# A change to a kernel

A Trainium2 kernel in raw Bass. Each change is traced through the code before it is run; then its result is given, and at the end why.

## The inputs

From the reference program:

~~~python
kernel_name = 'mk_early_fusion_embed_d2_tok_img768_r4_dc90ab'
~~~

The reference program's inputs, by name, type and shape:

~~~text
x: float32 [8, 3, 128, 128]
x_txt: int32 [8, 77]
mask_BS_i2_0: int32 [8, 77]
L0_tok_gamma: float32 [3840]
L0_tok_beta: float32 [3840]
L0_tok_W: float32 [3840, 192]
L0_tok_b: float32 [192]
L0_txt_token_table: float32 [8000, 192]
L0_txt_segm_table: float32 [3, 192]
L0_attn_W_qkv: float32 [192, 576]
L0_attn_W_proj: float32 [192, 192]
L0_attn_b_proj: float32 [192]
L0_attn_gamma: float32 [192]
L0_attn_beta: float32 [192]
L0_attn_random_features: float32 [64, 16]
L0_ffn_router_w: float32 [8, 192]
L0_ffn_w1: float32 [8, 512, 192]
L0_ffn_w2: float32 [8, 192, 512]
L1_attn_W_attn: float32 [192, 576]
L1_attn_W_proj: float32 [192, 192]
L1_ffn_gate_w: float32 [8, 192]
L1_ffn_w1: float32 [8, 512, 192]
L1_ffn_w2: float32 [8, 192, 512]
L1_ffn_w3: float32 [8, 512, 192]
L1_ffn_ws1: float32 [512, 192]
L1_ffn_ws2: float32 [192, 512]
L1_ffn_ws3: float32 [512, 192]
~~~

## The kernel

This version passes the check below. Parts that the changes do not touch are left out, as marked.

~~~python
from contextlib import ExitStack
import numpy as np
import concourse.bass as bass
from concourse import mybir
ALU = mybir.AluOpType
ACT = mybir.ActivationFunctionType
F32 = mybir.dt.float32
BF16 = mybir.dt.bfloat16
I32 = mybir.dt.int32
AX = mybir.AxisListType.X
B, SIDE, PATCH, CH = 8, 128, 16, 3
NP_ = (SIDE // PATCH) ** 2
VOCAB, NSEG = 8000, 3
NS = 77
C = 192
HC = C // 2
NH, DH, M = 12, 16, 64
NE, HID = 8, 512
HT = HID // 128
# ... lines 20 to 22 left out
KP = 128
NJ = -(-NPIX // KP)
# ... lines 25 to 29 left out
NTOK = B * (NP_ + NS)
NT = -(-NTOK // 128)
ROWS = [min(128, NTOK - 128 * t) for t in range(NT)]
OFF = [128 * t for t in range(NT)]
TT = NT - IT
# ... lines 35 to 39 left out
PAIR = 2 * (DH + 1)
NK = NP_ + NS
# ... lines 42 to 50 left out
A1 = dict(q=(0, 4 * NTOK), kT=(4512, 2 * NTOK), vi=(6800, B * 6 * 32), vz=(8336, B * 6 * 96), attT=(12944, 2 * NTOK),
          pT=(15200, 3 * 9 * NS), negm=(17279, 2 * HC), negT=(17471, 2 * 128), rec=(17727, 2 * 128), cst=(17983, 128 + 2 * NS + 32 + 64 + NK))
W1 = (2 * HID, 3 * HID)
ES = (W1[0] + HT * C, W1[1] + HT * C)
# ... lines 55 to 69 stand in the diff
            return ctx.enter_context(nc.sbuf_tensor(name, shape, dt))
        def sem(name):
            return ctx.enter_context(nc.semaphore(name))
        arena = sb("arena", [128, ARENA])
        def at(place):
# ... lines 75 to 82 stand in the diff
        rstd = sb("rstd", [128, 2, NT])
        mhalf = sb("mhalf", [128, NT])
        ident = sb("ident", [128, 128])
        identb = sb("identb", [128, 128], BF16)
        ones = sb("ones", [128, 128])
        ids = sb("ids", [128, 2 * TT], I32)
        idx = sb("idx", [128, 3, 2 * TT], I32)
        gb = sb("gb", [KP, 2, NG, NJ])
        mult = sb("mult", [KP, NJ])
# ... lines 92 to 106 left out
        rt = sb("rt", [128, 6, NT, NE])
        rs = sb("rs", [128, 6, NT])
        run = sb("run", [128, 3, NE])
# ... lines 110 to 129 stand in the diff
        x2_done, fold0, folded, strip_ps, strip_sb, tok_ps, sg_sb, tok_h, text_h = (
            sem(n) for n in ("x2_done", "fold0", "folded", "strip_ps", "strip_sb", "tok_ps", "sg_sb", "tok_h", "text_h"))
        mult_set, var_in, rs_out, mhalf_set = (sem(n) for n in ("mult_set", "var_in", "rs_out", "mhalf_set"))
        xn_ready = [sem(f"xn_ready{k}") for k in range(4)]
        tp_ps, tp_out = sem("tp_ps"), sem("tp_out")
        qk_ps, qk_sq, qk_out = (sem(n) for n in ("qk_ps", "qk_sq", "qk_out"))
        v_ps, v_out, ph_ps, ph_out, kv_ps, kv_top, kv_low = (sem(n) for n in ("v_ps", "v_out", "ph_ps", "ph_out", "kv_ps", "kv_top", "kv_low"))
        den_ps, den_sb, rden_set, bc_ps = (sem(n) for n in ("den_ps", "den_sb", "rden_set", "bc_ps"))
        o0_ps, den_out, att0, y0_ps, y0_out, xnb, yn, hb, h1 = (
            sem(n) for n in ("o0_ps", "den_out", "att0", "y0_ps", "y0_out", "xnb", "yn", "hb", "h1"))
        lg_ps = [sem(f"lg_ps{k}") for k in range(2)]
        rt_in = [sem(f"rt_in{k}") for k in range(2)]
        rt_exp = [sem(f"rt_exp{k}") for k in range(2)]
        masks_set = sem("masks_set")
        imp_in, imp_ps, imp_read = sem("imp_in"), sem("imp_ps"), sem("imp_read")
# ... lines 145 to 152 stand in the diff
            [sem(f"{n}{k}") for k in range(2)] for n in ("xt_ps", "xt_sb", "up_ps", "up_act", "up_sb", "dn_ps", "dn_sb", "added"))
        xt_top, xt_low = sem("xt_top"), sem("xt_low")
        staged = [sem(f"staged{k}") for k in range(2)]
        back = [sem(f"back{t}") for t in range(NT)]
        q1_ps, q1_act, q1_dve, v1_ps, v1_img, v1_txt = (sem(n) for n in ("q1_ps", "q1_act", "q1_dve", "v1_ps", "v1_img", "v1_txt"))
        s_ps, mx_set, nt_ps, nt_sb, st_ps, s_exp, p_mask, o1_ps, att1, y1_ps, h3 = (
            sem(n) for n in ("s_ps", "mx_set", "nt_ps", "nt_sb", "st_ps", "s_exp", "p_mask", "o1_ps", "att1", "y1_ps", "h3"))
        dve_step, pool_step = sem("dve_step"), sem("pool_step")
# ... lines 161 to 189 left out
        own_img = cst[0:HC, 0:128]
        own_txt = cst[0:HC, 128:128 + 2 * NS].rearrange("p (z n) -> p z n", z=2)
        one_img = cst[:, 128 + 2 * NS:160 + 2 * NS]
# ... lines 193 to 200 stand in the diff
        ys = at(MB["ys"]).rearrange("p (z n) -> p z n", z=2)
        yback = at(MB["back"]).rearrange("p (k t n) -> p k t n", k=2, t=NT)
        shT = at(MB["sh"]).rearrange("p (s i n) -> p s i n", s=3, i=HT)
        sa = at(MB["sa"]).rearrange("p (s n) -> p s n", s=2)
        wsh1 = [wsh[0:HC, q * 2 * HID:(q + 1) * 2 * HID].rearrange("p (c n) -> p c n", c=2) for q in range(2)]
        wsh2 = wsh[:, 4 * HID:].rearrange("p (i n) -> p i n", i=HT)
        Xs, Ys = (d["Xs0"], d["Xs1"]), d["Ys"]
        LAST = NSLOT - 1
        ws = [at(MB[f"ws{k}"]).rearrange("p (z n) -> p z n", z=2) for k in range(2)]
        PIPE0, PAIRS = 2, (NSLOT - 5) // 2
        NEED = [sum(BOFF[b] < OFF[t] + ROWS[t] for b in range(NB)) for t in range(NT)]
        UNITS = [(t, None, h) for t in range(IT) for h in range(2)] + [(None, b, h) for b in range(B) for h in range(2)]
        IMG_UNITS = 2 * IT
# ... lines 214 to 223 left out
        NORMED = 6
# ... lines 225 to 242 left out
        TILES = list(range(NT))
        BC_BANK = (7, 6, 7)
        def kv_blocks(t, z):
            rows = slice(64 * z, 64 * z + 64)
            src = PS[rows, 6 + t % 2, 0:12 * PAIR].rearrange("p (r b z e) -> p r b z e", r=6, b=2, z=2)[:, :, :, z, :]
            return src[:, :, :, 0:DH], src[:, :, :, DH:DH + 1]
        block = ctx.enter_context(nc.Block())
        @block.sync
        def _(sp):
            def load_expert(k, e, dst=None):
# ... lines 253 to 274 stand in the diff
                for t in TILES:
                    P = ROWS[t]
                    sp.dma_start(yback[0:P, :, t, :], rows[t, 0:P]).then_inc(back[t], 16)
            sp.dma_start(ids[:], d["ids"]).then_inc(ld_ids, 16)
            sp.dma_start(gb[:], d["gb"]).then_inc(ld_tokc, 16)
            sp.dma_start(mult[:], d["mult"]).then_inc(ld_tokc, 16)
            sp.dma_start(tokb[:], d["tokb"]).then_inc(ld_tokc, 16)
            for c in range(NCH):
                js = slice(JC * c, JC * c + JC)
                sp.dma_start(xT[:, js, :], d["xT"][:, js, :]).then_inc(ld_x[c], 16)
                sp.dma_start(wt[:, c], d["wt"][:, c]).then_inc(ld_w[c], 16)
            for buf, name in ((ident[:], "ident"), (pos, "pos")):
                sp.dma_start(buf, d[name]).then_inc(ld_const, 16)
            for buf, name in ((wqkv, "wqkv"), (bd, "bd"), (nbd, "nbd"), (wproj0, "wproj0"), (rows3, "rows3")):
                sp.dma_start(buf[:], d[name]).then_inc(ld_a0, 16)
# ... lines 290 to 303 stand in the diff
            for e in range(4, NE):
                load_expert(0, e)
            sp.wait_ge(ph_ps, NB)
            sp.dma_start(at(A0["sel"]), d["sel"]).then_inc(ld_a0, 16)
            sp.wait_ge(ph_ps, len(PHI))
            for e in (2, 3):
                load_expert(0, e)
            sp.wait_ge(kv_ps, IT)
            load_expert(0, 0)
# ... lines 313 to 322 stand in the diff
            for t in TILES:
                sp.wait_ge(added[1], 2 * (t - t % 3) + 3 + t % 3 + 1)
                sp.dma_start(out[OFF[t]:OFF[t] + ROWS[t], :], H[0:ROWS[t], t, :]).then_inc(stored, 16)
            sp.wait_ge(stored, 16 * NT)
        @block.gpsimd
        def _(pool):
            steps = [0]
            def step(ins):
                steps[0] += 1
                ins.then_inc(pool_step, 1)
                pool.wait_ge(pool_step, steps[0])
# ... lines 334 to 341 left out
            pool.memset(ones[:], 1.0).then_inc(ones_set, 1)
# ... lines 343 to 345 left out
            for b in range(TT):
                P = ROWS[IT + b]
                pool.indirect_dma_start(out=H[0:P, IT + b, :], out_offset=None, in_=d["table"],
                                        in_offset=bass.IndirectOffsetOnAxis(ap=idx[0:P, 2, b:b + 1], axis=0)).then_inc(gathered, 16)
                pool.indirect_dma_start(out=seg[0:P, b, :], out_offset=None, in_=d["segt"],
                                        in_offset=bass.IndirectOffsetOnAxis(ap=idx[0:P, 2, TT + b:TT + b + 1], axis=0)).then_inc(gathered, 16)
# ... lines 352 to 367 left out
            for n, t in enumerate(TILES_TF):
                P = ROWS[t]
                pool.wait_ge(tp_ps, TP_XN0 + n + 1)
                pool.tensor_tensor(out=xn[0:P, t, :], in0=xn[0:P, t, :], in1=rows3[0:P, 0, :], op=ALU.add).then_inc(xnb, 1)
                pool.tensor_tensor(out=H[0:P, t, :], in0=H[0:P, t, :], in1=rows3[0:P, 2, :], op=ALU.add).then_inc(hb, 1)
            pool.wait_ge(ph_ps, len(PHI))
# ... lines 374 to 408 stand in the diff
            for _, _, tiles in CHUNK:
                rsqrt_tiles(tiles)
            pool.wait_ge(ld_a1, 64)
            pool.tensor_copy(identb[:], ident[:]).then_inc(masks_set, 1)
            pool.tensor_copy(cmask[:], cmaskf[:]).then_inc(masks_set, 1)
            for u in range(AFTER_UNITS):
# ... lines 415 to 417 left out
                if u < IMG_UNITS:
                    for z in range(2):
                        p = pT[64 * z:64 * z + 64, u % 3, 0:384].rearrange("p (x n) -> p x n", x=6)
                        done = pool.affine_select(out=p, in_=p, pattern=[[0, 6], [1, NP_]], base=0, channel_multiplier=-1,
                                                  compare_op=ALU.is_ge, fill=0.0)
                        if z == 0:
                            step(done)
                    done.then_inc(p_mask, 1)
                else:
                    p = pT[0:NS, u % 3, 3 * NS:9 * NS].rearrange("p (x n) -> p x n", x=6)
                    pool.affine_select(out=p, in_=p, pattern=[[0, 6], [1, NS]], base=0, channel_multiplier=-1,
                                       compare_op=ALU.is_ge, fill=0.0).then_inc(p_mask, 1)
# ... lines 430 to 436 stand in the diff
            A = nc.scalar.activation
            def tp_evac(n, t, dst, bank=None):
                off, P = t if isinstance(t, tuple) else (OFF[t], ROWS[t])
                act.wait_ge(tp_ps, n + 1)
                A(dst[:, :, off:off + P], PS[0:HC, 6 + n % 2 if bank is None else bank, 0:256].rearrange("p (h n) -> p h n", h=2)[:, :, 0:P],
                  ACT.Copy).then_inc(tp_out, 1)
            act.wait_ge(ld_tokc, 48)
            A(weff[:, :, C:C + 1], mult[:].unsqueeze(2), ACT.Copy).then_inc(mult_set, 1)
            for c in range(NCH):
                js = slice(JC * c, JC * c + JC)
                act.wait_ge(ld_x[c], 16)
                A(x2[:, js, :], xT[:, js, :], ACT.Square).then_inc(x2_done, 1)
                act.wait_ge(ld_w[c], 16)
                for jj in range(JC):
                    j = JC * c + jj
                    A(weff[:, j, 0:C], wt[:, c, 0, jj, :], ACT.Copy, scale=gb[:, 0, 0, j:j + 1]).then_inc(fold0, 1)
            act.wait_ge(strip_ps, 1)
            A(x2sum, PS[:, 5, :], ACT.Copy).then_inc(strip_sb, 1)
            act.wait_ge(strip_ps, 2)
            A(wsum.rearrange("p (u n) -> p u n", u=2), PS[:, 6:8, 0:C], ACT.Copy).then_inc(strip_sb, 1)
            act.wait_ge(tok_ps, 2)
            A(sgbw[:], PS[:, 4, 0:2 * C], ACT.Copy).then_inc(sg_sb, 1)
            for n, t in enumerate(TILES_TF[:TT]):
                tp_evac(TP_XN0 + n, t, xnT)
            def squared(n):
                (off, N, _), s, h = QK[n]
                if n < QTEXT:
                    act.wait_ge(qk_ps, n + 1)
                    src = PS[0:HC, QK_BANK[n], 0:N]
                    A(qkT[s][:, h, off:off + N], src, ACT.Copy).then_inc(qk_out, 1)
# ... lines 467 to 469 left out
                A(sq[s][:, h, off:off + N], src, ACT.Square).then_inc(qk_sq, 1)
            def values(n):
                t = BTILES[n]
                act.wait_ge(v_ps, n + 1)
                if t >= IT:
                    A(v0[0:NS, t - IT, :, 0:DH], PS[0:NS, 6 + n % 2, 0:C].rearrange("p (h e) -> p h e", h=NH),
                      ACT.Copy).then_inc(v_out, 1)
                else:
                    for bb in range(2):
                        rows = slice(64 * bb, 64 * bb + 64)
                        A(v0i[rows, t, :, bb, :, 0:DH], PS[rows, 6 + n % 2, 0:C].rearrange("p (r z e) -> p r z e", r=6, z=2),
                          ACT.Copy).then_inc(v_out, 1)
# ... lines 482 to 510 left out
            for t in range(IT):
                act.wait_ge(kv_ps, t + 1)
                num, ksum = kv_blocks(t, 1)
                rows = slice(64, 128)
                A(kvn[rows, 2 * t:2 * t + 2, :, DH:2 * DH].rearrange("p b r c -> p r b c"), num, ACT.Copy).then_inc(kv_low, 1)
                A(kvd[rows, 2 * t:2 * t + 2, :, 11:12].rearrange("p b r c -> p r b c"), ksum, ACT.Copy).then_inc(kv_low, 1)
            act.wait_ge(den_ps, 1)
            A(rden[:, 0, :], PS[:, 6, 0:2 * NK], ACT.Copy, bias=float(M) * 1e-6).then_inc(den_sb, 1)
            for s, (_, places, w) in enumerate(SPANS):
                N = len(places) * w
                act.wait_ge(bc_ps, s + 1)
                A(den[:, s, 0, 0:N], PS[:, BC_BANK[s], 0:N], ACT.Copy).then_inc(den_out, 1)
                A(den[0:64, s, 1, 0:N], PS[64:128, 3 + s, 0:N], ACT.Copy).then_inc(den_out, 1)
            def turned_rows(k, j, z):
                act.wait_ge(xt_ps[k], j + 1)
                if not isinstance(j, int) or j >= 2:
                    act.wait_ge(up_ps[k], j - 1)
                if k == 0:
                    A(xsT[0:HC, z, :, :], PS[0:HC, 6 + z, 0:256].rearrange("p (c n) -> p c n", c=2), ACT.Copy).then_inc(xt_sb[k], 1)
                else:
                    A(xsT[:, z, 0, :], PS[:, 6 + z, 0:128], ACT.Copy).then_inc(xt_top, 1)
                    for half in range(2):
                        A(xsT[64 * half:64 * half + 64, z, 1, :], PS[0:64, 6 + z, 128:256], ACT.Copy).then_inc((xt_low, xt_sb[k])[half], 1)
            def activate(k, j, z):
# ... lines 535 to 537 left out
                A(hact[:, z, :], PS[:, 2 * z, :], ACT.Silu).then_inc(up_act[k], 1)
            def result(k, j, z, round_):
                act.wait_ge(dn_ps[k], j + 1)
                if round_ is not None:
                    act.wait_ge(ys_out[k][z], 16 * round_)
                A(ys[:, z, :], PS[:, 4 + z, 0:C], ACT.Copy).then_inc(dn_sb[k], 1)
            def slots(k):
# ... lines 545 to 557 left out
                for s in range(PIPE0 + 2 * PAIRS, NSLOT):
                    if s + 1 <= LAST:
                        activate(k, s + 1, (s + 1) % 2)
                    if s + 2 <= LAST:
                        turned_rows(k, s + 2, s % 2)
                    result(k, s, s % 2, s // 2)
# ... lines 564 to 572 stand in the diff
                for t in TILES[done:need]:
                    tp_evac(TP_XN2 + t, t, xnT)
                done = need
                if c == 0:
                    for h in range(2):
                        act.wait_ge(q1_ps, h + 1)
                        for z in range(2):
                            A(qm[:, z, h, 0:N], PS[0:HC, h, 0:N], ACT.Copy, scale=qmask[:, z:z + 1]).then_inc(q1_act, 1)
            act.wait_ge(v_ones1, 2)
            def turned_max(u):
# ... lines 583 to 586 left out
                A(negT[:, u % 2, 0:P], PS[0:HC, 2, 384:384 + P], ACT.Copy).then_inc(nt_sb, 1)
            def probs(u):
# ... lines 589 to 591 left out
                if u < IMG_UNITS:
                    A(pT[:, u % 3, 0:384].rearrange("p (i n) -> p i n", i=3), PS[:, 3:6, 0:128], ACT.Exp).then_inc(s_exp, 1)
                else:
                    A(pT[:, u % 3, 0:3 * NS].rearrange("p (i n) -> p i n", i=3), PS[:, 3:6, 0:NS], ACT.Exp).then_inc(s_exp, 1)
                    A(pT[0:NS, u % 3, 3 * NS:9 * NS].rearrange("p (i n) -> p i n", i=3), PS[0:NS, 3:6, NS:3 * NS],
                      ACT.Exp).then_inc(s_exp, 1)
            for b in range(B):
                act.wait_ge(v1_ps, 2 * b + 1)
                for z in range(2):
                    rows = slice(64 * z, 64 * z + 64)
                    A(vi[rows, b, :, DH * z:DH * z + DH], PS[rows, 4 + 2 * (b % 2), 0:HC].rearrange("p (r e) -> p r e", e=DH),
                      ACT.Copy).then_inc(v1_img, 1)
                if 2 * b == MAX0_TURNED:
                    turned_max(0)
            for u in range(STEPS):
                if 1 <= u < AFTER_UNITS:
                    turned_max(u)
                if u in QK1_AT and QK1_AT[u][1] == 0:
# ... lines 610 to 612 left out
                    for z in range(2):
                        A(qm[:, z, h, off:off + N], PS[0:HC, spare_bank(u), 0:N], ACT.Copy, scale=qmask[:, z:z + 1]).then_inc(q1_act, 1)
# ... lines 615 to 618 left out
            def shared(n):
                N = CHUNK[n // HT][1]
                act.wait_ge(u_ps, n + 1)
                if n >= 2:
                    act.wait_ge(g_out, n - 1)
                A(sa[:, n % 2, 0:N], PS[:, 2 * (n % 2), 0:N], ACT.Silu).then_inc(u_act, 1)
            shared(0)
# ... lines 626 to 632 stand in the diff
        def _(dve):
            V = nc.vector
            steps, norms = [0], [0]
            def step(ins):
                steps[0] += 1
                ins.then_inc(dve_step, 1)
                dve.wait_ge(dve_step, steps[0])
# ... lines 640 to 649 left out
            def ln_power(tiles):
                P, t0, n = ROWS[tiles[0]], tiles[0], len(tiles)
                dve.wait_ge(dve_step, steps[0])
                V.tensor_scalar(rstd[0:P, 0, t0:t0 + n], mv[0:P, t0:t0 + n, 1], EPS, None, ALU.add).then_inc(var_in, 1)
# ... lines 654 to 656 left out
            def tile_scale(tiles, src, done):
                P = ROWS[tiles[0]]
                for t in tiles:
                    V.tensor_scalar(xn[0:P, t, :], src[0:P, t, :], mv[0:P, t, 0:1], rstd[0:P, 1, t:t + 1],
                                    ALU.subtract, ALU.mult).then_inc(done, 1)
# ... lines 662 to 674 left out
            for k, size in enumerate((VOCAB, NSEG)):
# ... lines 676 to 678 left out
                V.tensor_scalar(idx[:, 2, own], idx[:, 1, own], 0.0, float(size - 1), ALU.max, ALU.min).then_inc(idx_set, 1)
# ... lines 680 to 720 left out
            for t in range(IT):
                dve.wait_ge(kv_ps, t + 1)
                num, ksum = kv_blocks(t, 0)
                rows = slice(0, 64)
# ... lines 725 to 787 left out
            def route_softmax(k):
# ... lines 789 to 794 left out
                V.tensor_tensor(out=rt[:, 0], in0=lg[:], in1=bc(rs[:, 0, :]), op=ALU.subtract).then_inc(rt_in[k], 1)
# ... lines 796 to 798 left out
                if k == 0:
                    V.tensor_tensor(out=rt[:, 1], in0=rt[:, 0], in1=bc(rs[:, 2, :]), op=ALU.mult).then_inc(imp_in, 1)
# ... lines 801 to 803 left out
            def route_pick(k):
# ... lines 805 to 814 left out
                V.tensor_tensor(out=rt[:, 4], in0=rt[:, 2], in1=rt[:, 3], op=ALU.add).then_inc(sel_in[k], 1)
# ... lines 816 to 818 left out
            def route_place(k):
# ... lines 820 to 823 left out
                c0 = NE * NT + NE
# ... lines 825 to 830 left out
                step(V.tensor_tensor(out=cnt[:, 2, :], in0=cnt[:, 1, :], in1=cnt[:, 0, :], op=ALU.subtract))
                step(V.scalar_tensor_tensor(out=by_expert(cnt[:, 3, :]), in0=tiles_of[:, 2, :].unsqueeze(2).broadcast_to([128, NE, NT]),
                                            scalar=float(CAP), in1=by_expert(cnt[:, 2, :]), op0=ALU.mult, op1=ALU.add))
                step(V.tensor_tensor(out=rt[:, 0], in0=PS[:, 7, 0:NE * NT].rearrange("p (t e) -> p t e", t=NT),
                                     in1=cnt[:, 3, :].rearrange("p (e t) -> p t e", e=NE), op=ALU.add))
# ... lines 836 to 852 stand in the diff
                    V.tensor_reduce(out=run[:, 0, :], in_=PS[:, 5, 0:NT * NE].rearrange("p (t e) -> p e t", t=NT),
                                    axis=AX, op=ALU.add).then_inc(imp_read, 1)
                    dve.wait_ge(imp_read, 1)
                    step(V.tensor_scalar(run[:, 1, :], run[:, 0, :], 1.0, 0.1, ALU.subtract, ALU.mult))
                    step(V.tensor_scalar(run[:, 2, :], run[:, 1, :], 1.0, 0.01, ALU.add, ALU.add))
# ... lines 858 to 867 left out
                for c in range(2):
                    step(V.tensor_tensor(out=cw[:, c, :], in0=cw[:, c, :], in1=rs[:, 5, :], op=ALU.mult))
            def stage(k, j, z):
                if not isinstance(j, int) or j >= 2:
                    dve.wait_ge(up_ps[k], j - 1)
# ... lines 873 to 879 stand in the diff
                V.tensor_tensor(out=hact[:, z, :], in0=hact[:, z, :], in1=PS[:, 2 * z + 1, :], op=ALU.mult).then_inc(up_sb[k], 1)
            def slots(k):
                for s in range(PIPE0):
# ... lines 883 to 896 left out
            def combine(k, tiles):
                for c in range(2):
                    for n, t in enumerate(tiles):
# ... lines 900 to 904 left out
                        V.scalar_tensor_tensor(out=H[0:P, t, :], in0=yback[0:P, c, t, :], scalar=cw[0:P, c, t:t + 1],
                                               in1=H[0:P, t, :], op0=ALU.mult, op1=ALU.add).then_inc(added[k], 1)
            def combine_and_wait(t):
                for _, _, tiles in CHUNK:
                    if t == tiles[0]:
                        combine(0, tiles)
                    if t in tiles:
# ... lines 912 to 927 stand in the diff
            def keys(c, h, bank):
                dve.wait_ge(q1_ps, 4 * c + 2 + h + 1)
                bs, ks = (slice(0, B), slice(0, NP_)) if c == 0 else (slice(4 * c - 4, 4 * c), slice(NP_, NK))
                dst = kT1[:, h, :].rearrange("p (b n) -> p b n", b=B)[:, bs, ks]
                V.tensor_copy(dst, PS[0:HC, bank, 0:CHUNK1[c][1]].rearrange("p (b n) -> p b n", n=ks.stop - ks.start)).then_inc(q1_dve, 1)
# ... lines 933 to 942 left out
            def divide(u):
# ... lines 944 to 949 left out
                V.tensor_tensor(out=attT1[:, h, off:off + N], in0=PS[0:HC, weigh_bank(u), 0:N], in1=rec[:, u % 2, 0:N],
                                op=ALU.mult).then_inc(att1, 1)
# ... lines 952 to 960 left out
            for u in range(STEPS):
# ... lines 962 to 967 left out
                if u in PROJECT_AT:
# ... lines 969 to 971 left out
                    V.tensor_tensor(out=H[0:P, t, :], in0=PS[0:P, spare_bank(u), 0:C], in1=H[0:P, t, :], op=ALU.add).then_inc(h3, 1)
# ... lines 973 to 984 left out
            def gate_shared(s, first=0, count=HT):
                N = CHUNK[s][1]
                for n in range(HT * s + first, HT * s + first + count):
                    dve.wait_ge(u_act, n + 1)
                    V.tensor_tensor(out=shT[:, s, n % HT, 0:N], in0=sa[:, n % 2, 0:N], in1=PS[:, 2 * (n % 2) + 1, 0:N],
                                    op=ALU.mult).then_inc(g_out, 1)
            def add_shared(s):
                for t in CHUNK[s][2]:
# ... lines 993 to 1007 stand in the diff
            gate_shared(2)
            add_shared(1)
# ... lines 1010 to 1017 left out
        def _(pe):
# ... lines 1019 to 1069 left out
            def keep_busy(bank, count):
                for _ in range(count):
                    mm(PS[:, bank, :], ident[:], wsh[:, 4 * HID:4 * HID + 512], start=True, stop=True, skip_group_check=True)
# ... lines 1073 to 1096 left out
            def feature(n):
# ... lines 1098 to 1100 left out
                for h in range(2) if kind == "k" else (r // 2,) if kind == "qt" else (r,):
                    for x, w, first in ((qkT, bd, True), (sq, nbd, False)):
                        for i in range(3):
                            rows, bank = slice(32 * i, 32 * i + 32), 3 * (n % 2) + i
# ... lines 1105 to 1133 left out
            for t in range(IT):
# ... lines 1135 to 1139 left out
                for r in range(6):
                    f, c0 = r * 128, 2 * PAIR * r
# ... lines 1142 to 1200 left out
            def logits(k, base, turned):
# ... lines 1202 to 1211 left out
                for t in TILES[turned:]:
                    pe.wait_ge(xn_ready[1 + 2 * k], t + 1)
# ... lines 1214 to 1217 left out
            def summed(bank, col, rows, src, last_sem):
                P, m = ROWS[-1], (NT - 1) * NE
                mm(PS[:, bank, col:col + m], rows, src[:, 0:NT - 1, :], start=True, stop=True)
                last = mm(PS[:, bank, col + m:col + NT * NE], rows[0:P, :], src[0:P, NT - 1, :], start=True, stop=True)
                if last_sem is not None:
                    last.then_inc(last_sem, 1)
            def ranks(k):
# ... lines 1225 to 1230 stand in the diff
                pe.wait_ge(xs_in[k][z], 16 * round_ + 16)
                if not isinstance(j, int) or j >= 2:
                    pe.wait_ge(xt_sb[k], j - 1)
# ... lines 1234 to 1236 left out
                last.then_inc(xt_ps[k], 1)
# ... lines 1238 to 1261 left out
            def down(k, j, z, e):
                pe.wait_ge((up_act, up_sb)[k][k], j + 1)
                if not isinstance(j, int) or j >= 2:
                    pe.wait_ge(dn_sb[k], j - 1)
                for it in range(HT):
                    w = arena[:, bass.ds(e + (WBASE[k] + W1[k] + it * C), C)]
# ... lines 1268 to 1274 stand in the diff
                up(k, 0, 0)
                turn_rows(k, 1, 1, 0)
                up(k, 1, 1)
                turn_rows(k, 2, 0, 1)
                down(k, 0, 0, first[0])
# ... lines 1280 to 1289 left out
                for s in range(PIPE0 + 2 * PAIRS, NSLOT):
# ... lines 1291 to 1293 left out
                    if s + 2 <= LAST:
                        turn_rows(k, s + 2, s % 2, (s + 2) // 2)
                    down(k, s, s % 2, e)
            logits(0, TP_XN1, 0)
            pe.wait_ge(imp_in, 1)
# ... lines 1299 to 1308 stand in the diff
            for n in range(8):
                pe.wait_ge(added[0], n + 1)
                keep_busy(5, 1)
# ... lines 1312 to 1317 left out
            done = 0
            for c, (_, _, need) in enumerate(CHUNK1):
                for t in TILES[done:need]:
                    pe.wait_ge(xn_ready[2], t + 1)
                    turn(TP_XN2 + t, t, xn)
                done = need
# ... lines 1324 to 1330 left out
            def causal(u):
# ... lines 1332 to 1334 left out
                P, c0, w, m0, n = (128, 0, NP_, 0, NP_) if u < IMG_UNITS else (NS, NP_, NK, NP_, NS)
# ... lines 1336 to 1447 left out
            for u in range(STEPS):
# ... lines 1449 to 1465 left out
                if u in TURN_AT:
                    b = TURN_AT[u]
                    pe.wait_ge(xn_ready[3], b + 1)
# ... lines 1469 to 1481 left out
            def hidden_shared(s, first=0, count=HT):
                off, N, _ = CHUNK[s]
                for n in range(HT * s + first, HT * s + first + count):
                    if n >= 2:
                        pe.wait_ge(g_out, n - 1)
                    for q in range(2):
                        for c in range(2):
                            last = mm(PS[:, 2 * (n % 2) + q, 0:N], wsh1[q][:, c, (n % HT) * 128:(n % HT) * 128 + 128],
                                      xnT[:, c, off:off + N], start=(c == 0), stop=(c == 1))
                    last.then_inc(u_ps, 1)
            def out_shared(s):
                pe.wait_ge(g_out, HT * s + HT)
# ... lines 1494 to 1500 left out
            pe.wait_ge(ld_sh, 16)
            pe.wait_ge(tp_out, TP_XN3)
            hidden_shared(0, 0, 1)
            pe.wait_ge(h3, NT)
            logits(1, TP_XN3, NORMED)
# ... lines 1506 to 1512 stand in the diff
            first = first_experts(1)
            out_shared(2)
            pe.wait_ge(ysh_acc, NT)
            slots(1, first)
def arrange(x, x_txt, mask_BS_i2_0, L0_tok_gamma, L0_tok_beta, L0_tok_W, L0_tok_b, L0_txt_token_table, L0_txt_segm_table,
# ... lines 1518 to 1582 left out
    row = np.arange(128)
# ... lines 1584 to 1592 left out
    def rows96(v):
        return np.concatenate([v, np.zeros((128 - HC, v.shape[1]), f)], 0)
    def gated(w1, w3, w2):
        return np.concatenate([w1[:, 0:128].T, w3[:, 0:128].T, np.concatenate([w1[:, 128:C].T, w3[:, 128:C].T], 0), down(w2)], 1)
    a["m0_w"] = np.stack([np.concatenate([rows96(up(L0_ffn_w1[e])), down(L0_ffn_w2[e])], 1) for e in range(NE)])
    a["m1_w"] = np.stack([gated(np.asarray(L1_ffn_w1[e]), np.asarray(L1_ffn_w3[e]), L1_ffn_w2[e]) for e in range(NE)])
# ... lines 1599 to 1607 stand in the diff
    from concourse.bass_utils import run_bass_kernel_spmd as _run
    nc = _bacc.Bacc("TRN2", target_bir_lowering=False, num_devices=1)
    arrays, aps = {}, {}
    for name, v in arrange(**{k: np.asarray(v) for k, v in inputs.items()}).items():
        v = np.ascontiguousarray(v)
# ... lines 1613 to 1619 stand in the diff
    got = np.asarray(r.results[0]["out_h"])
    return np.concatenate([got[:B * NP_].reshape(B, NP_, C), got[B * NP_:].reshape(B, NS, C)], 1)
~~~

## The check

Each version is built for the chip and then run in the instruction-level simulator with its race detector on. The run must end, and the outputs must be finite and agree with the reference within bounds. A version can fail by a data race, a semaphore race, a deadlock, NaN or inf, wrong values, a read of memory that it has not written, or a refusal by the build. The simulator fills memory that was never written with NaN and refuses most reads of bytes that still belong to an earlier tile. The race detector takes semaphore waits and drains, with what follows from them, as order. Queue order serves between TensorE's matmuls and transposes, except in the row-tile case below; on another engine it does not order a compute instruction's write after an earlier compute instruction's read, whatever the distance. It also counts as data races, when nothing orders them, two engines on one PSUM bank and 32-partition quadrant, reads included; two matmuls from different row tiles of one tiling mode into one bank and quadrant; and two Pool instructions in which different Q7 cores both read or both write the same 16 partitions, the cores being counted from each operand's start partition. A wait on an engine's compute instruction covers its earlier compute instructions. Most reads of SBUF or PSUM bytes last written under another tensor's name are refused, padding included.

## Change 1, to the kernel above

~~~diff
--- before.py
+++ after.py
@@ -55,15 +55,16 @@
 SHW = 4 * HID + HT * C
 ARENA = A0["attTb"][0] + A0["attTb"][1] + 6 * ES[0]
 WBASE = (ARENA - NE * ES[0], ARENA - NE * ES[1])
-MB = dict(xs=(0, 2 * (C + 1)), xsT=(386, 4 * 128), act=(898, 2 * HID), ys=(2946, 2 * C),
+MB = dict(xs=(0, 2 * C), xsT=(386, 4 * 128), act=(898, 2 * HID), ys=(2946, 2 * C),
           back=(3330, 2 * NT * C), sh=(3330, 3 * HT * 512), sa=(9474, 2 * 512), ws0=(13000, 2 * W1[0]), ws1=(12600, 2 * W1[1]))
 CAP = 128
 NSLOT = (2 * NTOK + NE * (CAP - 1)) // CAP
 MAXT = -(-NTOK // CAP)
 CHOICE = 128 * NT
+ROUND = 8388608.0
+HOT = (10500, 2 * NT * 64 + NT * 3 * NSLOT)
 DUMP = 2 * 128
 NY = DUMP + 2 * CHOICE
-SENT_A = 5
 def build(nc, d, out):
     with ExitStack() as ctx:
         def sb(name, shape, dt=F32):
@@ -75,8 +76,7 @@
             return arena[:, place[0]:place[0] + place[1]]
         PS = ctx.enter_context(nc.psum_tensor("PS", [128, 8, 512], F32))
         H = sb("H", [128, NT, C])
-        xnd = sb("xnd", [128, NT, C + 1])
-        xn = xnd[:, :, 0:C]
+        xn = sb("xn", [128, NT, C])
         xnT = sb("xnT", [HC, 2, NTOK])
         bnst = sb("bnst", [128, NT, 6])
         mv = sb("mv", [128, NT, 2])
@@ -110,20 +110,21 @@
         cw = sb("cw", [128, 3, NT])
         cnt = sb("cnt", [128, 4, NE * NT])
         tiles_of = sb("tiles_of", [128, 4, NE])
-        place = sb("place", [128, 2, NT], I32)
+        row_of = sb("row_of", [128, NSLOT], I32)
+        spot = sb("spot", [128, 3, 2 * NT])
+        spare = sb("spare", [128, NSLOT])
         eidf = sb("eidf", [1, NSLOT, NE])
         eids = sb("eids", [1, NSLOT])
         eid = sb("eid", [1, NSLOT], I32)
-        routec = sb("routec", [128, NE * NT + NE + NE * MAXT + NSLOT + NT + 128])
-        blank = sb("blank", [128, 2, C + 1])
-        dest = sb("dest", [128, 4], I32)
+        routec = sb("routec", [128, NE * NT + NE + NE * MAXT + 3 * NSLOT + 2 * NT + 1 + 2 * 128])
+        dest = sb("dest", [128, NSLOT], I32)
         wsh = sb("wsh", [128, SHW])
         ld_tokc, ld_const, ld_ids, ld_a0, ld_moe, ld_a1 = (
             sem(n) for n in ("ld_tokc", "ld_const", "ld_ids", "ld_a0", "ld_moe", "ld_a1"))
         ld_x = [sem(f"ld_x{c}") for c in range(NCH)]
         ld_w = [sem(f"ld_w{c}") for c in range(NCH)]
         ld_e = [sem("ld_e0"), sem("ld_e1")]
-        ld_sh, ld_blank, slots_zero = sem("ld_sh"), sem("ld_blank"), sem("slots_zero")
+        ld_sh = sem("ld_sh")
         gathered, idx_set = sem("gathered"), sem("idx_set")
         stored = sem("stored")
         ones_set, lg_set, v_ones0, v_ones1, kv_zero = (sem(n) for n in ("ones_set", "lg_set", "v_ones0", "v_ones1", "kv_zero"))
@@ -145,8 +146,8 @@
         rank_ps, sel_in, placed = ([sem(f"{n}{k}") for k in range(2)] for n in ("rank_ps", "sel_in", "placed"))
         u_ps, u_act, g_out = sem("u_ps"), sem("u_act"), sem("g_out")
         ysh_ps, ysh_acc = sem("ysh_ps"), sem("ysh_acc")
-        sent_a, sent_b, sent, rows_set, dest_set = (
-            [sem(f"{n}{k}") for k in range(2)] for n in ("sent_a", "sent_b", "sent", "rows_set", "dest_set"))
+        xn_out, slot_hot, row_hot, hot_row, hot_tile, table_ps, row_set, dest_set = (
+            sem(n) for n in ("xn_out", "slot_hot", "row_hot", "hot_row", "hot_tile", "table_ps", "row_set", "dest_set"))
         xs_in = [[sem(f"xs_in{k}_{z}") for z in range(2)] for k in range(2)]
         ys_out = [[sem(f"ys_out{k}_{z}") for z in range(2)] for k in range(2)]
         xt_ps, xt_sb, up_ps, up_act, up_sb, dn_ps, dn_sb, added = (
@@ -193,8 +194,14 @@
         one_txt = cst[0:NS, 160 + 2 * NS:224 + 2 * NS].rearrange("p (z n) -> p z n", z=2)
         cmaskf = cst[:, 224 + 2 * NS:]
         attT1 = at(A1["attT"])[0:HC].rearrange("p (h n) -> p h n", h=2)
-        tri = routec[:, NE * NT + NE + NE * MAXT + NSLOT + NT:]
-        token = routec[:, NE * NT + NE + NE * MAXT + NSLOT:NE * NT + NE + NE * MAXT + NSLOT + NT]
+        r0 = NE * NT + NE + NE * MAXT
+        slot_no, blank_row, to_blank, tile_base, row_no = (
+            routec[:, r0 + a:r0 + b] for a, b in ((0, NSLOT), (NSLOT, 2 * NSLOT), (2 * NSLOT, 3 * NSLOT), (3 * NSLOT, 3 * NSLOT + 2 * NT),
+                                                  (3 * NSLOT + 2 * NT, 3 * NSLOT + 2 * NT + 1)))
+        line_no, tri = (routec[:, r0 + 3 * NSLOT + 2 * NT + 1 + a:r0 + 3 * NSLOT + 2 * NT + 1 + a + 128] for a in (0, 128))
+        hot = at(HOT)
+        rowhot = hot[:, 0:2 * NT * 64].bitcast(BF16).rearrange("p (i n) -> p i n", i=2 * NT)
+        slothot = hot[:, 2 * NT * 64:].bitcast(BF16).rearrange("p (i g n) -> p i g n", i=2 * NT, g=3)
         xs = at(MB["xs"]).rearrange("p (z n) -> p z n", z=2)
         xsT = at(MB["xsT"]).rearrange("p (z c n) -> p z c n", z=2, c=2)
         hact = at(MB["act"]).rearrange("p (z n) -> p z n", z=2)
@@ -253,22 +260,13 @@
                 w = arena[:, WBASE[k] + e * ES[k]:WBASE[k] + (e + 1) * ES[k]] if dst is None else dst[:]
                 done = ld_e[k] if dst is None else ld_sh
                 sp.dma_start(w, d[f"m{k}_w"][e] if dst is None else d["sh_w"]).then_inc(done, 16)
-            def load_slots(k, j, z):
-                if not isinstance(j, int) or j >= 2:
-                    sp.wait_ge(xt_ps[k], j - 1)
-                    sp.wait_ge(dest_set[k], j - 1)
-                sp.dma_start(xs[:, z, :], Xs[k][bass.ds(j * CAP, CAP), :]).then_inc(xs_in[k][z], 16)
+            def store_rows(k, tiles):
+                rows = Xs[k].rearrange("(c t p) n -> t p c n", c=2, p=128)
+                for t in tiles:
+                    P = ROWS[t]
+                    sp.wait_ge(xn_ready[2 * k + 1], t + 1)
+                    sp.dma_start(rows[t, 0:P], xn[0:P, t, :].unsqueeze(1).broadcast_to([P, 2, C])).then_inc(xn_out, 16)
             def slots(k):
-                sp.wait_ge(sent_a[k], 16 * SENT_A)
-                sp.wait_ge(sent_b[k], 16 * (NT - SENT_A))
-                sp.wait_ge(sent[k], 16 * NT)
-                for j in range(PIPE0 + 4):
-                    load_slots(k, j, j % 2)
-                with sp.Fori(0, PAIRS - 1) as i:
-                    for z in range(2):
-                        load_slots(k, PIPE0 + 4 + 2 * i + z, z)
-                for j in range(PIPE0 + 4 + 2 * (PAIRS - 1), NSLOT):
-                    load_slots(k, j, j % 2)
                 for z in range(2):
                     sp.wait_ge(ys_out[k][z], 16 * ((NSLOT + 1 - z) // 2))
                 rows = Ys[DUMP:NY, :].rearrange("(c t p) n -> t p c n", c=2, p=128)
@@ -290,14 +288,7 @@
             for buf, name in ((rw, "rw"), (rank, "rank")):
                 sp.dma_start(buf[:], d[name]).then_inc(ld_moe, 16)
             sp.dma_start(routec[:], d["routec"]).then_inc(ld_moe, 16)
-            sp.dma_start(blank[:], d["blank"]).then_inc(ld_blank, 16)
             load_expert(1, NE, wsh)
-            sp.wait_ge(ld_blank, 16)
-            for k in range(2):
-                for z in range(2):
-                    pairs = Xs[k][0:2 * (NSLOT // 2) * CAP, :].rearrange("(j z p) c -> z p j c", z=2, p=CAP)[z]
-                    sp.dma_start(pairs, blank[:, z, :].unsqueeze(1).broadcast_to([128, NSLOT // 2, C + 1])).then_inc(slots_zero, 16)
-                sp.dma_start(Xs[k][LAST * CAP:NSLOT * CAP, :], blank[:, LAST % 2, :]).then_inc(slots_zero, 16)
             for buf, name in ((wat, "wat"), (wproj1, "wproj1"), (qmask, "qmask")):
                 sp.dma_start(buf[:], d[name]).then_inc(ld_a1, 16)
             sp.wait_ge(tok_ps, 2)
@@ -313,10 +304,13 @@
             sp.wait_ge(y0_ps, NT)
             load_expert(0, 1)
             sp.dma_start(cst, d["cst"]).then_inc(ld_a1, 16)
+            store_rows(0, TILES)
             slots(0)
             for e in range(2, NE):
                 load_expert(1, e)
+            store_rows(1, TILES[:NORMED])
             sp.wait_ge(y1_ps, NT)
+            store_rows(1, TILES[NORMED:])
             for e in range(2):
                 load_expert(1, e)
             slots(1)
@@ -374,35 +368,34 @@
             pool.memset(at((A0["kvn"][0], A0["kvn"][1] + A0["kvd"][1])), 0.0).then_inc(kv_zero, 1)
             for tiles in [CHUNK[0][2]] * 2 + [(4, 5)] * 2 + LATE:
                 rsqrt_tiles(tiles)
-            def dispatch(k):
-                pool.wait_ge(slots_zero, 96)
-                for c, tiles, done in ((0, TILES[:SENT_A], sent_a), (0, TILES[SENT_A:], sent_b), (1, TILES[:SENT_A], sent),
-                                       (1, TILES[SENT_A:], sent)):
-                    pool.wait_ge(placed[k], c + 1)
-                    pool.wait_ge(rows_set[k], 1 if c == 0 else 2 if tiles[0] == 0 else 3)
-                    for t in tiles:
-                        pool.indirect_dma_start(out=Xs[k], out_offset=bass.IndirectOffsetOnAxis(ap=place[0:ROWS[t], c, t:t + 1], axis=0),
-                                                in_=xnd[0:ROWS[t], t, :], in_offset=None).then_inc(done[k], 16)
-            def keep_rows(k, j):
-                if j >= 4:
-                    pool.wait_ge(ys_out[k][j % 2], 16 * (j // 2 - 1))
-                pool.wait_ge(xs_in[k][j % 2], 16 * (j // 2 + 1))
-                pool.tensor_copy(dest[:, j % 4:j % 4 + 1], xs[:, j % 2, C:C + 1]).then_inc(dest_set[k], 1)
+            def scale_tiles(k):
+                pool.wait_ge(slot_hot, k + 1)
+                pool.tensor_tensor(out=slothot[:, :, 2, :], in0=slothot[:, :, 0, :],
+                                   in1=tile_base.unsqueeze(2).broadcast_to([128, 2 * NT, NSLOT]), op=ALU.mult).then_inc(hot_tile, 1)
+            def gather(k, j):
+                if j == 0:
+                    pool.wait_ge(xn_out, 16 * NT * (k + 1))
+                    pool.wait_ge(row_set, k + 1)
+                if j >= 2:
+                    pool.wait_ge(xt_ps[k], j - 1)
+                pool.indirect_dma_start(out=xs[:, j % 2, :], out_offset=None, in_=Xs[k],
+                                        in_offset=bass.IndirectOffsetOnAxis(ap=row_of[:, j:j + 1], axis=0)).then_inc(xs_in[k][j % 2], 16)
             def scatter(k, j):
-                pool.wait_ge(dest_set[k], j + 1)
+                if j == 0:
+                    pool.wait_ge(dest_set, k + 1)
                 pool.wait_ge(dn_sb[k], j + 1)
-                pool.indirect_dma_start(out=Ys, out_offset=bass.IndirectOffsetOnAxis(ap=dest[:, j % 4:j % 4 + 1], axis=0),
+                pool.indirect_dma_start(out=Ys, out_offset=bass.IndirectOffsetOnAxis(ap=dest[:, j:j + 1], axis=0),
                                         in_=ys[:, j % 2, :], in_offset=None).then_inc(ys_out[k][j % 2], 16)
             def slots(k):
-                for j in range(2):
-                    keep_rows(k, j)
                 for s in range(NSLOT):
-                    if s + 2 <= LAST:
-                        keep_rows(k, s + 2)
+                    if s + 4 <= LAST:
+                        gather(k, s + 4)
                     scatter(k, s)
             for tiles in LATE:
                 rsqrt_tiles(tiles)
-            dispatch(0)
+            scale_tiles(0)
+            for j in range(4):
+                gather(0, j)
             pool.memset(at((A1["vi"][0], A1["vi"][1] + A1["vz"][1])), 0.0).then_inc(v_ones1, 1)
             pool.memset(negm, 0.0).then_inc(v_ones1, 1)
             slots(0)
@@ -430,7 +423,9 @@
                 pool.wait_ge(p_mask, u + 1)
             for tiles in LATE:
                 rsqrt_tiles(tiles)
-            dispatch(1)
+            scale_tiles(1)
+            for j in range(4):
+                gather(1, j)
             slots(1)
         @block.scalar
         def _(act):
@@ -564,9 +559,13 @@
             def route_exp(k):
                 act.wait_ge(rt_in[k], 1)
                 A(rt[:, 0], rt[:, 0], ACT.Exp).then_inc(rt_exp[k], 1)
+            def scale_rows(k):
+                act.wait_ge(slot_hot, k + 1)
+                A(slothot[:, :, 1, :], slothot[:, :, 0, :], ACT.Copy, scale=row_no).then_inc(hot_row, 1)
             for t in TILES:
                 tp_evac(TP_XN1 + t, t, xnT)
             route_exp(0)
+            scale_rows(0)
             slots(0)
             done = 0
             for c, (off, N, need) in enumerate(CHUNK1):
@@ -626,7 +625,10 @@
             for t in TILES[NORMED:]:
                 tp_evac(TP_XN3 + t - NORMED, t, xnT)
             route_exp(1)
-            for n in range(1, 3 * HT):
+            for n in range(1, HT - 1):
+                shared(n)
+            scale_rows(1)
+            for n in range(HT - 1, 3 * HT):
                 shared(n)
             slots(1)
         @block.vector
@@ -836,17 +838,31 @@
                 for c in range(2):
                     step(V.tensor_tensor(out=rt[:, 5], in0=rt[:, 0], in1=rt[:, 2 + c], op=ALU.mult))
                     step(V.tensor_reduce(out=rs[:, 3 + c, :], in_=rt[:, 5], axis=AX, op=ALU.add))
-                    V.tensor_copy(place[:, c, :], rs[:, 3 + c, :]).then_inc(placed[k], 1)
+            def slot_onehots(k):
+                at_ = rs[:, 3:5, :].rearrange("p c t -> p (c t)")
+                step(V.tensor_scalar(spot[:, 0, :], at_, 1.0 / CAP, 0.5 / CAP - 0.5, ALU.mult, ALU.add))
+                step(V.tensor_scalar(spot[:, 1, :], spot[:, 0, :], ROUND, None, ALU.add))
+                step(V.tensor_scalar(spot[:, 0, :], spot[:, 1, :], ROUND, None, ALU.subtract))
+                V.tensor_tensor(out=slothot[:, :, 0, :], in0=spot[:, 0, :].unsqueeze(2).broadcast_to([128, 2 * NT, NSLOT]),
+                                in1=slot_no.unsqueeze(1).broadcast_to([128, 2 * NT, NSLOT]), op=ALU.is_equal).then_inc(slot_hot, 1)
+                step(V.scalar_tensor_tensor(out=spot[:, 2, :], in0=spot[:, 0, :], scalar=-float(CAP), in1=at_, op0=ALU.mult, op1=ALU.add))
+            def row_onehots(k, c):
+                ks = slice(NT * c, NT * c + NT)
+                V.tensor_tensor(out=rowhot[:, ks, :], in0=spot[:, 2, ks].unsqueeze(2).broadcast_to([128, NT, CAP]),
+                                in1=line_no.unsqueeze(1).broadcast_to([128, NT, CAP]), op=ALU.is_equal).then_inc(row_hot, 1)
+            def rows_of_slots(k):
+                dve.wait_ge(table_ps, k + 1)
+                found, row = PS[:, 7, 256:256 + NSLOT], PS[:, 7, 256 + NSLOT:256 + 2 * NSLOT]
+                V.tensor_copy(row_of[:], row).then_inc(row_set, 1)
+                step(V.tensor_tensor(out=spare[:], in0=found, in1=to_blank, op=ALU.mult))
+                step(V.tensor_tensor(out=spare[:], in0=spare[:], in1=blank_row, op=ALU.add))
+                V.tensor_tensor(out=dest[:], in0=row, in1=spare[:], op=ALU.add).then_inc(dest_set, 1)
+            def slot_experts(k):
+                c0 = NE * NT + NE
                 step(V.tensor_tensor(out=eidf[:], in0=routec[0:1, c0 + NE * MAXT:c0 + NE * MAXT + NSLOT].unsqueeze(2).broadcast_to([1, NSLOT, NE]),
                                      in1=tiles_of[0:1, 1, :].unsqueeze(1).broadcast_to([1, NSLOT, NE]), op=ALU.is_ge))
                 step(V.tensor_reduce(out=eids[:], in_=eidf[:], axis=AX, op=ALU.add))
                 V.tensor_scalar(eid[:], eids[:], float(NE - 1), float(ES[k]), ALU.min, ALU.mult).then_inc(placed[k], 1)
-            def number_rows(k):
-                V.tensor_copy(xnd[:, :, C], token).then_inc(rows_set[k], 1)
-            def second_rows(k, half):
-                ts = (slice(0, SENT_A), slice(SENT_A, NT))[half]
-                dve.wait_ge((sent_a, sent_b)[half][k], 16 * (ts.stop - ts.start))
-                V.tensor_scalar(xnd[:, ts, C], token[:, ts], float(CHOICE), None, ALU.add).then_inc(rows_set[k], 1)
             def route_weights(k):
                 if k == 0:
                     dve.wait_ge(imp_ps, 1)
@@ -873,7 +889,7 @@
                 e = dve.value_load(eid[0:1, bass.ds(j, 1)], min_val=0, max_val=(NE - 1) * ES[k])
                 V.tensor_copy(ws[k][0:RW[k], z, :], arena[0:RW[k], bass.ds(e + (WBASE[k]), W1[k])]).then_inc(staged[k], 1)
             def first_staged(k):
-                dve.wait_ge(placed[k], 3)
+                dve.wait_ge(placed[k], 1)
                 dve.wait_ge(ld_e[k], 16 * NE)
             def gate(k, j, z):
                 dve.wait_ge(up_act[k], j + 1)
@@ -912,16 +928,18 @@
                         dve.wait_ge(added[0], 2 * tiles[0] + len(tiles) + t - tiles[0] + 1)
             layernorm(late, H, h_in, xn_ready[1])
             dve.wait_ge(ld_moe, 48)
-            number_rows(0)
             route_softmax(0)
             route_pick(0)
             route_place(0)
+            slot_onehots(0)
+            for c in range(2):
+                row_onehots(0, c)
+            rows_of_slots(0)
+            slot_experts(0)
             first_staged(0)
             for j in range(2):
                 stage(0, j, j)
             route_weights(0)
-            second_rows(0, 0)
-            second_rows(0, 1)
             slots(0)
             layernorm(CHUNK, H, combine_and_wait, xn_ready[2])
             dve.wait_ge(ld_a1, 64)
@@ -993,15 +1011,19 @@
                     P = ROWS[t]
                     dve.wait_ge(ysh_ps, t + 1)
                     V.tensor_tensor(out=H[0:P, t, :], in0=PS[0:P, 4 + t % 2, 0:C], in1=H[0:P, t, :], op=ALU.add).then_inc(ysh_acc, 1)
-            number_rows(1)
             route_softmax(1)
             route_pick(1)
             gate_shared(0, 0, 1)
             route_place(1)
-            gate_shared(0, 1, HT - 1)
-            second_rows(1, 0)
+            gate_shared(0, 1, 1)
+            slot_onehots(1)
+            gate_shared(0, 2, 1)
+            row_onehots(1, 0)
+            gate_shared(0, 3, 1)
+            row_onehots(1, 1)
             gate_shared(1, 0, 1)
-            second_rows(1, 1)
+            rows_of_slots(1)
+            slot_experts(1)
             gate_shared(1, 1, HT - 1)
             route_weights(1)
             add_shared(0)
@@ -1225,6 +1247,18 @@
                 pe.wait_ge(sel_in[k], 1)
                 summed(7, 0, tri, rt[:, 4], None)
                 summed(7, NE * NT, ones[:], rt[:, 4], rank_ps[k])
+            def slot_table(k):
+                pe.wait_ge(hot_row, k + 1)
+                pe.wait_ge(hot_tile, k + 1)
+                for i in range(2 * NT):
+                    P = ROWS[i % NT]
+                    if i % NT == 0:
+                        pe.wait_ge(row_hot, 2 * k + i // NT + 1)
+                    mm(PS[:, 7, 256:256 + 2 * NSLOT], rowhot[0:P, i, :], slothot[0:P, i, 0:2, :].rearrange("p g n -> p (g n)"),
+                       start=(i == 0), stop=False, skip_group_check=True)
+                    last = mm(PS[:, 7, 256 + NSLOT:256 + 2 * NSLOT], rowhot[0:P, i, :], slothot[0:P, i, 2, :],
+                              start=False, stop=(i == 2 * NT - 1), skip_group_check=True)
+                last.then_inc(table_ps, 1)
             def expert(k, j):
                 return pe.value_load(eid[0:1, bass.ds(j, 1)], min_val=0, max_val=(NE - 1) * ES[k])
             def turn_rows(k, j, z, round_):
@@ -1268,7 +1302,8 @@
                     last = mm(PS[:, 4 + z, 0:C], hact[:, z, 128 * it:128 * it + 128], w, start=(it == 0), stop=(it == HT - 1))
                 last.then_inc(dn_ps[k], 1)
             def first_experts(k):
-                pe.wait_ge(placed[k], 3)
+                pe.wait_ge(placed[k], 1)
+                pe.wait_ge(dest_set, k + 1)
                 return [expert(k, j) for j in range(2)]
             def slots(k, first):
                 turn_rows(k, 0, 0, 0)
@@ -1299,10 +1334,11 @@
             summed(5, 0, ones[:], rt[:, 1], imp_ps)
             ranks(0)
             pe.wait_ge(imp_read, 1)
+            pe.wait_ge(ld_sh, 16)
+            keep_busy(0, 5)
+            slot_table(0)
+            keep_busy(0, 3)
             first = first_experts(0)
-            pe.wait_ge(ld_sh, 16)
-            pe.wait_ge(rows_set[0], 3)
-            keep_busy(0, 13)
             slots(0, first)
             pe.wait_ge(ld_a1, 64)
             pe.wait_ge(dn_sb[0], NSLOT)
@@ -1506,7 +1542,9 @@
             hidden_shared(0, 1, 1)
             ranks(1)
             hidden_shared(0, 2, HT - 2)
-            hidden_shared(1)
+            hidden_shared(1, 0, 1)
+            slot_table(1)
+            hidden_shared(1, 1, HT - 1)
             out_shared(0)
             hidden_shared(2)
             out_shared(1)
@@ -1599,9 +1637,11 @@
     a["sh_w"] = np.concatenate([rows96(up(L1_ffn_ws1)), rows96(up(L1_ffn_ws3)), down(L1_ffn_ws2)], 1)
     row = [(np.arange(NE * NT) % NT != 0), np.ones(NE), np.tile(CAP * np.arange(MAXT), NE), np.arange(NSLOT)]
     row = np.broadcast_to(np.concatenate(row).astype(f), (128, NE * NT + NE + NE * MAXT + NSLOT))
-    token = DUMP + np.arange(128, dtype=f)[:, None] + 128 * np.arange(NT, dtype=f)[None, :]
-    a["blank"] = np.stack([np.concatenate([np.zeros((128, C), f), 128 * z + np.arange(128, dtype=f)[:, None]], 1) for z in range(2)], 1)
-    a["routec"] = np.concatenate([row, token, np.triu(np.ones((128, 128), f), 1)], 1)
+    line = np.arange(128, dtype=f)[:, None]
+    blank_row = line + 128 * (np.arange(NSLOT) % 2)
+    tile_base = np.broadcast_to(128 * np.arange(2 * NT), (128, 2 * NT))
+    a["routec"] = np.concatenate([row, blank_row, DUMP - blank_row, tile_base, line, np.broadcast_to(line.T, (128, 128)),
+                                  np.triu(np.ones((128, 128), f), 1)], 1).astype(f)
     return a
 def kernel(**inputs):
     import concourse.bacc as _bacc
@@ -1613,7 +1653,7 @@
         arrays[f"in_{name}"] = v
         aps[name] = nc.dram_tensor(f"in_{name}", v.shape, mybir.dt.from_np(v.dtype), kind="ExternalInput").ap()
     out = nc.dram_tensor("out_h", (NTOK, C), F32, kind="ExternalOutput").ap()
-    for name, shape in (("Xs0", (NSLOT * CAP, C + 1)), ("Xs1", (NSLOT * CAP, C + 1)), ("Ys", (NY, C))):
+    for name, shape in (("Xs0", (2 * CHOICE, C)), ("Xs1", (2 * CHOICE, C)), ("Ys", (NY, C))):
         aps[name] = nc.dram_tensor(name, shape, F32).ap()
     build(nc, aps, out)
     r = _run(nc, [arrays], core_ids=[0])
~~~

### Trace

1. Hunks in order.
   - Constants: `xs` narrows to 2·C, `ROUND = 8388608.0` and `HOT` are added, and `SENT_A` goes.
   - Buffers: `xn` becomes its own tensor. `row_of`, `spot`, `spare` and a wider `routec`/`dest` arrive. `place`, `blank` and `xnd` go.
   - Semaphores: `sent*`, `rows_set`, `ld_blank` and `slots_zero` go. `xn_out, slot_hot, row_hot, hot_row, hot_tile, table_ps, row_set, dest_set` arrive.
   - Views: `rowhot` and `slothot` as bf16 in the arena.
   - SP: `store_rows` replaces `load_slots` and the blank fills.
   - Pool: `scale_tiles`, and `gather` in place of `dispatch`/`keep_rows`.
   - ACT: `scale_rows`.
   - DVE: `slot_onehots`, `row_onehots`, `rows_of_slots`, `slot_experts`.
   - PE: `slot_table` on bank 7, columns 256 up.
   - Host: new `routec` columns; `Xs` shape (2·CHOICE, C).

2. Numbers. NTOK = 8·141 = 1128, NT = 9, last tile 104 rows. NSLOT = (2256+1016)//128 = 25. CHOICE = 1152, DUMP = 256, NY = 2560. HOT = (10500, 1152+675), ending at 12327. `rowhot` has 2304 bf16 = 18·128, and `slothot` has 1350 = 18·3·25. Both shapes fit. `routec` is 72+8+72+75+18+1+256 columns on both sides.

3. HOT's neighbours. `sa` ends at 10498 and `ws1` starts at 12600, so the layer's own buffers do not touch it. `vz` covers 8336–12944, so Pool's `v_ones1` memset overlaps HOT. That memset follows `gather(0, 0)`, which waits `row_set`. DVE raises it after `table_ps`, PE's last read of HOT. In layer 1, DVE writes HOT after the attention tail, where `h3` has already consumed the projections built from `vz`. A0's places are left out, so the layer 0 overlap with them cannot be checked.

4. `xn` write after read. SP's stores read `xn`, and DVE rewrites it at the next normalisation. The chain is `xn_out` ≥ 144 in `gather(0,0)`, then scatters, `ys_out`, SP's `back` loads, and the combine preceding that normalisation. `pool.wait_ge(xn_out, 16 * NT * (k + 1))` closes it. It also orders the DRAM stores before the gathers.

5. Gather loop. j = 0, 1 pass on `row_set`. j = 2 needs `xt_ps` ≥ 1 and j = 3 needs 2; PE turns these without any scatter. In the middle, s = 10: gather 14 needs `xt_ps` ≥ 13, meaning slot 12 has been turned, and the printed tail puts `turn_rows(k, s + 2, …)` before `down(k, s, …)`. At the end, s = 20 gathers slot 24. No cycle appears. `dest` now has 25 columns, so no column is reused inside a layer.

6. Bank 7. `ranks` writes columns 0–143 and DVE reads them, 0–71 last. `slot_table` waits `hot_row` and `hot_tile`, both after `slot_hot`, which DVE issues after its stepped read. DVE's table reads precede `dest_set`, and `first_experts` waits `dest_set` before `turn_rows` writes bank 7. Is the second matmul's accumulation sound? The Trainium skill's PSUM page says a matmul without `first_mm` adds where the bit is set. The first matmul has set bits over 256–305, and the second adds over 281–305. That is the intended sum.

7. Values of the table. For choice i = c·9+t and partition p, row = p + 128·i. p ≤ 127 and 128·17 = 2176 are exact in bf16. Found lines give dest = 256 + row; others give row 0 and a dump row. This is consistent with `Xs` laid out as (c t p), provided every choice has a one in `slothot`.

8. Does `slot_onehots` give that? For place = 128·s + q the first instruction gives v = s + q/128 + 1/256 − 1/2, within s ± 0.496. The second adds 8388608 = 2^23 and stores fp32, and the third subtracts it.
   - s = 5, q = 0: 4.504 + 2^23. Above 2^23 the fp32 spacing is 1, so it rounds to 5. Correct.
   - s = 24, q = 127: 24.496 rounds to 24. Correct.
   - s = 0, q = 127: 0.496 rounds to 0. Correct.
   - s = 0, q = 0: v = −0.49609. The sum falls just below 2^23, where the fp32 spacing is 0.5. The candidates are 8388607.5 and 8388608, and the nearer is 8388607.5. Subtracting gives −0.5, not 0.
   - s = 0, q = 31: v = −0.2539, nearer −0.5. s = 0, q = 32: v = −0.2461, giving 0.
   So places 0 to 31 get −0.5. The VectorE page says its compute is fp32, and `spot` is fp32, so nothing carries the extra precision.

9. Is place 0 in use? The ranks come from `tri`, `np.triu(..., 1)`, an exclusive count. `cnt[:, 2]` is the inclusive count minus own, and `tiles_of[:, 2]` times CAP is the expert base. The old code wrote row `place` of `Xs` and loaded slot j from `j * CAP`, with slot 0's expert taken from `slot_no >= tiles_of`. The first expert with any choice therefore starts at place 0. Its first 32 choices, or fewer if it has fewer, are affected on every input.

10. Consequence. For these choices `is_equal` against `slot_no` 0..24 is all zero, so `slothot` groups 0, 1 and 2 are zero. `spot[:, 2]` becomes q + 64, but the product with zero `slothot` adds nothing. Lines 0–31 of slot 0 come out with found = 0, row 0 and dest in the dump rows 0–31. The affected choices' rows in `Ys`, at 256 + row, are never scattered to in layer 0.

11. The reader: SP's `sp.dma_start(yback[0:P, :, t, :], rows[t, 0:P])` takes every choice row from `Ys[DUMP:NY]`. Before the change all were written; now up to 32 were not. Unwritten memory is NaN, so this load reads NaN. `scalar_tensor_tensor` computes yback·cw + H from those rows. No later line masks them.

12. Remaining places. Layer 1's schedule: `shared(2)` needs `g_out` ≥ 1, and DVE's gates 0 and 1 precede `slot_hot`. Gate 3 needs `u_act` 4, after `scale_rows(1)`, which needs only `slot_hot`. PE's `slot_table(1)` needs `row_hot` 3 and 4, the latter after gate 3, and hidden n = 4 needs `g_out` ≥ 3, given by gate 2. No deadlock shows. Pool touches only SBUF in `scale_tiles`, which is legal.

13. Ranking. The orders traced close. The rounding fault is certain on every schedule, first met in layer 0's `yback` load, when rows of `Ys` that no scatter wrote are read back as NaN. It could instead be classed as an unwritten read, or as wrong values if the DRAM were zeroed. Since unwritten memory is described as filled with NaN, the forecast is NaN.

Verdict before the run: it produces NaN or inf (chance of passing: 4 in 100).

### Result

The version deadlocked.

~~~text
DeadlockException: Deadlock detected!
simulate(): machine quiescent with 17 timeline(s) still parked — deadlock:
  core 0 I-1002: parked on SemWait { wait: SyncWait { sync_type: semaphore, id: 204, ant_name: Some("xt_ps0"), wait_mode: sem_ge_imm, wait_value: Some(1), wait_reg: None }, receive_overhead_ns: 8 }
  core 0 I-112: parked on SemWait { wait: SyncWait { sync_type: semaphore, id: 200, ant_name: Some("ys_out0_0"), wait_mode: sem_ge_imm, wait_value: Some(208), wait_reg: None }, receive_overhead_ns: 0 }
  core 0 I-1867: parked on SemWait { wait: SyncWait { sync_type: semaphore, id: 193, ant_name: Some("table_ps"), wait_mode: sem_ge_imm, wait_value: Some(1), wait_reg: None }, receive_overhead_ns: 7 }
[cut]
~~~

## Trying a fix

DVE is parked on table_ps >= 1 in rows_of_slots(0); SP's 208 is its ys_out0_0 wait, and xt_ps0 >= 1 fits a wait for the first slot. The rest is cut. The change put rows_of_slots(0) before route_weights(0), whose reduce raises imp_read. PE waits imp_read >= 1 before slot_table(0), which raises table_ps, so each holds the other. PE must issue the table first and take that wait before slots(0), where down writes bank 5. The table uses bank 7 and keep_busy bank 0; moving the wait keeps DVE's order. Layer 1 raises no imp_read, so it lacks the cycle. Step 8's separate fault would follow: below 2^23 the spacing is 0.5, so places 0 to 31 round to -0.5. 12582912 keeps every sum where the spacing is 1.

~~~diff
--- before.py
+++ after.py
@@ -62,5 +62,5 @@
 MAXT = -(-NTOK // CAP)
 CHOICE = 128 * NT
-ROUND = 8388608.0
+ROUND = 12582912.0
 HOT = (10500, 2 * NT * 64 + NT * 3 * NSLOT)
 DUMP = 2 * 128
@@ -1334,5 +1334,4 @@
             summed(5, 0, ones[:], rt[:, 1], imp_ps)
             ranks(0)
-            pe.wait_ge(imp_read, 1)
             pe.wait_ge(ld_sh, 16)
             keep_busy(0, 5)
@@ -1340,4 +1339,5 @@
             keep_busy(0, 3)
             first = first_experts(0)
+            pe.wait_ge(imp_read, 1)
             slots(0, first)
             pe.wait_ge(ld_a1, 64)
~~~

PE can now finish the table, DVE can pass rows_of_slots(0) and reach the reduce, and PE still waits for it before slots(0). The rounding now gives 0 for -0.49609 and 24 for 24.496. The main risk is an uncovered overlap of HOT with layer 0 places that are left out, or a bank 0 read that only imp_read ordered; sel_in likely covers that read. Chance of passing: 77 in 100.

The patched version passed the check.

The patched version passed, so the cycle is gone and nothing behind it failed; it was not run on a chip. The patch cures the fault, adds no wait and gives up no part of the change. Both changes ran together, so neither the NaN forecast in the trace nor the need for the new `ROUND` is shown by a run. The forecast's cover for bank 0 through `sel_in` leans on left-out lines.

## Why change 1 failed

The rule comes from the code's waits: a queue issues in order, so a wait placed before a producer must not need work that the producer releases. Before the change the same PE wait was harmless, because no printed DVE line from `route_place(0)` to `route_weights(0)` waited for PE work after it.

A chip would hang as well (not run): the Trainium skill's hang page names unsatisfiable semaphore waits as a usual cause.

The trace in hindsight. Step 12 looked for cycles in layer 1 only, and step 5 only among the gathers. Step 5 let j = 0 and 1 pass on `row_set`, which in layer 0 DVE raises only behind its `table_ps` wait, so they never passed. No step visited `pe.wait_ge(imp_read, 1)`, an unchanged line three lines above the inserted `slot_table(0)`. Step 6 listed two of the waits inside `slot_table` and not the one on `imp_read` before it. Step 13's "The orders traced close" therefore left layer 0's PE order untraced. Writing the two queues side by side would have shown the cycle.

The rounding fault of step 8 holds as fp32 arithmetic, but the NaN forecast from it was never reached, since the deadlock stops layer 0 before any scatter. In the patched version `ROUND = 12582912.0` is 1.5·2^23, where the spacing is 1 on both sides, so the fault is absent there. Step 13 ranked it as the first failure, although the `yback` load, where it was to be met, lies behind the `table_ps` wait.

To carry over. When a change adds a new handshake between two engines, list the waits already standing before the new producer on its queue, and check that none of them depends, directly or through a third engine, on work that comes only after the other engine's new wait.
